# A change to a kernel

A Trainium2 kernel in raw Bass. Each change is traced through the code before it is run; then its result is given, and at the end why.

## The inputs

From the reference program:

~~~python
kernel_name = 'mk_seq_preln_d1_jaxref_r4_24ad5a'
_drawn_inputs = setup_inputs
def setup_inputs(seed: int=0):
    np.random.seed(seed)
    _w = jnp.asarray
    def _L0_attn_setup():
        import jax, jax.numpy as jnp
        import numpy as np
        import math
        DIM = 256
        NUM_HEADS = 16
        HEAD_DIM = DIM // NUM_HEADS
        MAX_BIAS = 8.0
        SCALE = HEAD_DIM ** (-0.5)
        def _alibi_slopes(n):
            def pow2(n):
                start = 2.0 ** (-2.0 ** (-(math.log2(n) - 3)))
                return [start * start ** i for i in range(n)]
            if math.log2(n).is_integer():
                return pow2(n)
            c = 2 ** math.floor(math.log2(n))
            return pow2(c) + _alibi_slopes(2 * c)[0::2][:n - c]
        def _rotate_half(t):
            t1, t2 = jnp.split(t, 2, axis=-1)
            return jnp.concatenate([-t2, t1], axis=-1)
        key = jax.random.key(seed)
        k1, k2, k3, k4 = jax.random.split(key, 4)
        B, N, C = (2, 512, DIM)
        x = jax.random.normal(k1, (B, N, C), dtype=jnp.float32)
        qkv_w = jax.random.normal(k2, (3 * C, C), dtype=jnp.float32) * C ** (-0.5)
        proj_w = jax.random.normal(k3, (C, C), dtype=jnp.float32) * C ** (-0.5)
        proj_b = jax.random.normal(k4, (C,), dtype=jnp.float32) * 0.01
        slopes = jnp.asarray(np.array(_alibi_slopes(NUM_HEADS), dtype=np.float32))
        return {'x': x, 'qkv_w': qkv_w, 'proj_w': proj_w, 'proj_b': proj_b, 'slopes': slopes}
    _L0_attn_in = _L0_attn_setup()
    def _L0_ffn_setup():
        import jax, jax.numpy as jnp
        import numpy as np
        key = jax.random.key(seed)
        k1, k2, k3, k4, k5 = jax.random.split(key, 5)
        d_in, d_out, r = (256, 256, 32)
        x = jax.random.normal(k1, (8, 2048, d_in), dtype=jnp.float32)
        W = jax.random.normal(k2, (d_out, d_in), dtype=jnp.float32) * (1.0 / np.sqrt(d_in))
        b = jax.random.normal(k3, (d_out,), dtype=jnp.float32) * 0.01
        V_r = jax.random.normal(k4, (d_in, r), dtype=jnp.float32) * (1.0 / np.sqrt(d_in))
        C = jax.random.normal(k5, (d_out, r), dtype=jnp.float32) * (1.0 / np.sqrt(r))
        return {'x': x, 'W': W, 'b': b, 'V_r': V_r, 'C': C}
    _L0_ffn_in = _L0_ffn_setup()
    _d = {'L0_attn_x': _L0_attn_in['x'], 'L0_attn_qkv_w': _L0_attn_in['qkv_w'], 'L0_attn_proj_w': _L0_attn_in['proj_w'], 'L0_attn_proj_b': _L0_attn_in['proj_b'], 'L0_attn_slopes': _L0_attn_in['slopes'], 'L0_ffn_W': _L0_ffn_in['W'], 'L0_ffn_b': _L0_ffn_in['b'], 'L0_ffn_V_r': _L0_ffn_in['V_r'], 'L0_ffn_C': _L0_ffn_in['C']}
    _x0 = _d['L0_attn_x']
    _d['L0_attn_x'] = jax.random.normal(jax.random.fold_in(jax.random.key(seed), 1), (32, 512, 256), dtype=_x0.dtype)
    del _x0
    return _d
def setup_inputs(seed=0):
    import zlib
    import numpy as np
    out = dict(_drawn_inputs(seed))
    spreads = {}
    factors = {'L0_attn_proj_b': 6.307, 'L0_ffn_b': 8.0}
    for name, (base, spread) in spreads.items():
        noise = np.random.default_rng([zlib.crc32(name.encode()), seed]).standard_normal(out[name].shape)
        drawn = base * np.exp(spread * noise) if base else spread * noise
        out[name] = jnp.asarray(drawn.astype(out[name].dtype))
    for name, factor in factors.items():
        out[name] = (out[name] * factor).astype(out[name].dtype)
    return out
~~~

## The kernel

This version passes the check below. Parts that the changes do not touch are left out, as marked.

~~~python
from contextlib import ExitStack
import numpy as np
import concourse.bass as bass
from concourse import mybir
F32 = mybir.dt.float32
F32R = mybir.dt.float32r
ALU = mybir.AluOpType
ACT = mybir.ActivationFunctionType
P = 128
NB, N, C = 32, 512, 256
H, D = 16, 16
T = N // P
KC = C // P
HG = 4
G = H // HG
NH = NB * H
R_LORA = 32
MAX_BIAS = 8.0
SCALE = float(D) ** -0.5
EPS = 1e-5
LOWEST = -3.0e38
PARTS = 3
BIAS_ROWS = 4 * (T - 1)
HALF = P // 2
QUARTERS, QUARTER = 4, 32
STEP = PARTS + 1
BIAS_ROW = PARTS
M_ROW = BIAS_ROW + STEP * BIAS_ROWS
M_ROWS = D - BIAS_ROWS
PAIRS = 4
FREE = (T - 1) * P
U_W = FREE + H * N
T_LAG, PV_LAG = 11, 12
QK_BEGIN = (-12, -9, -5, -2)
FIRST_SLOT = -21
END_SLOT = (NB - 1) * H + 45
# ... lines 37 to 41 left out
    def rows(first, second):
        a = np.stack([first.T, second.T], 0)
        return np.broadcast_to(a[None, :, :, None, :], (2, 2, D // 2, PAIRS, N)).reshape(P, N).astype(f)
    q = np.arange(P, dtype=f)[:, None]
    before = np.minimum(np.arange(P, dtype=f)[None, :] - q, 0).astype(f)
# ... lines 47 to 59 left out
    def spread(a):
        return np.broadcast_to(a[None, :, None, :], (2, D, PAIRS, a.shape[-1])).reshape(P, -1)
# ... lines 62 to 75 left out
def layer(nc, x, qkv_w, proj_w, proj_b, slopes, w, wb, v_r, c_r, consts, out):
    ctx = ExitStack()
    with ctx:
        def sb(name, shape, dt=F32):
            return ctx.enter_context(nc.sbuf_tensor(name, shape, dt))
        def ps(name, shape, dt=F32):
            return ctx.enter_context(nc.psum_tensor(name, shape, dt))
        def sem(name):
            return ctx.enter_context(nc.semaphore(name))
# ... lines 85 to 95 left out
        minus_half = sb("minus_half", [P, T])
        eps = sb("eps", [P, T])
        ones = sb("ones", [P, 1])
        spread_den = sb("spread_den", [P, KC, T, P])
        no_max = spread_den[T * H:T * H + M_ROWS, 0, :, :].rearrange("x t p -> x (t p)")
        slope_of_row = sb("slope_of_row", [P, 2])
        pick = sb("pick", [P, 2 + 2 * PAIRS + 1])
        x_in = sb("x_in", [P, T, C])
        x2t = x_in[:, :, :].rearrange("p a b -> p (a b)").rearrange("p (k n) -> p k n", k=KC)
        stats = sb("stats", [P, 2, T, 6])
        mean_var = sb("mean_var", [P, 2, T, 2])
        var_eps = sb("var_eps", [P, 2, T])
        rstd = sb("rstd", [P, 2, T])
        x_hat = sb("x_hat", [P, T, C])
        y = x_hat
        xt = sb("xt", [P, KC, N])
        raw = sb("raw", [P, N])
        rope_a = sb("rope_a", [P, 2, N])
        rope_b = sb("rope_b", [P, 2, N])
        swapped = sb("swapped", [P, 2, N])
# ... lines 116 to 128 left out
        x1 = sb("x1", [P, T, C])
        x_hat2 = sb("x_hat2", [P, T, C])
# ... lines 131 to 133 left out
        ps_misc = ps("ps_misc", [P, 512])
# ... lines 135 to 142 left out
        slope_step = sem("slope_step")
        alibi_done = sem("alibi_done")
        rows_done = sem("rows_done")
        rows_placed = sem("rows_placed")
        max_cleared = sem("max_cleared")
        x_loaded = sem("x_loaded")
        bn_done, bn_done2 = sem("bn_done"), sem("bn_done2")
        aggr_done, aggr_done2 = sem("aggr_done"), sem("aggr_done2")
        veps_done, veps_done2 = sem("veps_done"), sem("veps_done2")
        rstd_done, rstd_done2 = sem("rstd_done"), sem("rstd_done2")
        centred, centred2 = sem("centred"), sem("centred2")
        xhat_done, xhat_done2 = sem("xhat_done"), sem("xhat_done2")
        xt_done = sem("xt_done")
        raw_done = sem("raw_done")
        turned_done = sem("turned_done")
        rope_done = sem("rope_done")
        swap_done = sem("swap_done")
# ... lines 160 to 181 left out
        x1_done = sem("x1_done")
        x1_biased = sem("x1_biased")
        x2t_done = sem("x2t_done")
        y_done = sem("y_done")
        stored = sem("stored")
# ... lines 187 to 196 left out
        before = wld2[:, 1152:1152 + P]
# ... lines 198 to 226 left out
        full_at, misc_free = {}, []
        def batch_at(slot, begin):
            b, off = divmod(slot - begin, H)
            return b if off == 0 and 0 <= b < NB else None
        def group_at(slot, begin):
            gg, off = divmod(slot - begin, HG)
            return gg if off == 0 and 0 <= gg < NB * G else None
        def half_at(slot, begin):
            hb, off = divmod(slot - begin, 8)
            return hb if off == 0 and 0 <= hb < 2 * NB else None
        def chunk_at(slot, after):
            for c, begin in enumerate(QK_BEGIN):
                b = batch_at(slot, begin + after)
                if b is not None:
                    return 4 * b + c
            return None
        def head_at(slot, begin):
            return slot - begin if 0 <= slot - begin < NH else None
        def operand(n, s):
            b, h = divmod(n, H)
            f, i, r = h // 8, h % 8 // 2, h % 2
            return at[r * HALF:(r + 1) * HALF, b % 2, f, i, s, :]
        def chunk_of(cc):
            b, c = divmod(cc, 4)
            return b, c // 2, c % 2
        def tensor_program():
            pe = nc.tensor
            def misc_bank():
                if misc_free:
                    emptied, count = misc_free[-1]
                    pe.wait_ge(emptied, count)
                return ps_misc[:, :]
            def misc_filled(matmul, name, emptied, count):
                matmul.then_inc(misc_full, 1)
                misc_free.append((emptied, count))
                full_at[name] = len(misc_free)
            def turn_tokens(kind, b, kc, src, ready, ready_count, done):
                bank = misc_bank()
                pe.wait_ge(ready, ready_count)
                for t in range(T):
                    ins = pe.transpose(bank[:, t * P:(t + 1) * P], src[:, t, kc * P:(kc + 1) * P], ident[:, :])
                misc_filled(ins, (kind, b, kc), done, KC * b + kc + 1)
            def project_qk(cc, kc, bank):
                b, f, s = chunk_of(cc)
                if kc == 0 and cc % 4 == 0:
                    pe.wait_ge(xt_done, KC * (b + 1))
                for q in range(QUARTERS):
                    col = s * C + f * P + q * QUARTER
                    ins = pe.matmul(bank[q * QUARTER:(q + 1) * QUARTER, :], wqkv_t[:, kc, col:col + QUARTER],
                                    xt[:, kc, :], start=(kc == 0), stop=(kc == KC - 1), skip_group_check=True)
                if kc == KC - 1:
                    misc_filled(ins, ("qk", cc), raw_done, cc + 1)
            def linear(half, bank, kind, b, u, src, weight, ready, ready_count, done):
                if u == 0 and half == 0:
                    pe.wait_ge(ready, ready_count)
                t = 2 * u + half
                for kc in range(KC):
                    for q in range(QUARTERS):
                        tok = t * P + q * QUARTER
                        ins = pe.matmul(bank[q * QUARTER:(q + 1) * QUARTER, half * C:(half + 1) * C],
                                        src[:, kc, tok:tok + QUARTER], weight[:, kc, :],
                                        start=(kc == 0), stop=(kc == KC - 1), skip_group_check=True)
                if half == 1:
                    misc_filled(ins, (kind, b, u), done, 2 * b + u + 1)
            def max_scores(n, t):
# ... lines 292 to 300 left out
                pe.matmul(ps_s[:, t % 2, :], operand(n, 0)[:, t * P:(t + 1) * P], operand(n, 1),
                          start=True, stop=True).then_inc(s_done, 1)
            def exp_scores(n, j):
                if n % 8 == 0 and j == 0:
                    pe.wait_ge(max_placed, 32 * (n // 8 + 1))
                if j % 2 == 0 and n:
                    pe.wait_ge(exp_done, 2 * n + j // 2 - 1)
                pe.matmul(ps_t[:, j, :], operand(n, 1)[:, j * P:(j + 1) * P], operand(n, 0),
                          start=True, stop=True).then_inc(t_done, 1)
            def weighted_values(n, j):
                gg, hh = divmod(n, HG)
                b, h = divmod(n, H)
                if h == 0 and j == 0:
                    pe.wait_ge(v_staged, 2 * (b + 1))
                if hh == 0 and j == 0 and gg:
                    pe.wait_ge(o_copied, gg)
                if j % 2 == 0:
                    pe.wait_ge(exp_done, 2 * n + j // 2 + 1)
                for t in range(T):
                    ins = pe.matmul(ps_o[32 * t:32 * t + D + 1, hh, :], v_one[:, b % 2, j, h, :],
                                    pt[:, h % 2, j, t * P:(t + 1) * P], start=(j == 0), stop=(j == T - 1),
                                    skip_group_check=True)
                if j == T - 1:
                    ins.then_inc(pv_done, 1)
            def max_rows(hb):
                bank = misc_bank()
                pe.wait_ge(max_split, hb + 1)
                for t in range(T):
                    ins = pe.transpose(bank[0:2 * 8, t * P:(t + 1) * P], max2[:, t, :], ident[:, :])
                misc_filled(ins, ("max", hb), max_turned, hb + 1)
            def spread_denominators(b, kc):
                bank = misc_bank()
                if kc == 0:
                    pe.wait_ge(den_done, 2 * b + 2)
                for t in range(T):
                    for q in range(QUARTERS):
                        ins = pe.matmul(bank[q * QUARTER:(q + 1) * QUARTER, t * P:(t + 1) * P],
                                        spread_den[:, kc, t, q * QUARTER:(q + 1) * QUARTER], den[:, :],
                                        start=True, stop=True, skip_group_check=True)
                misc_filled(ins, ("den", b, kc), attn_done, KC * b + kc + 1)
# ... lines 341 to 344 left out
            for a in range(2):
                ins = pe.transpose(flat_o[0:R_LORA, C + a * P:C + (a + 1) * P], cr_nat[:, a, :], ident[:, :])
            ins.then_inc(prepared, 1)
            for kc in range(KC):
                for a in range(6):
                    pe.transpose(flat_t[:, (kc * 6 + a) * P:(kc * 6 + a + 1) * P],
                                 wq_nat[:, a, kc * P:(kc + 1) * P], ident[:, :])
            for kc in range(KC):
                for a in range(2):
                    ins = pe.transpose(ps_s[:, kc, a * P:(a + 1) * P], proj_turn[:, a, kc, :], ident[:, :])
            ins.then_inc(weights_turned, 1)
            pe.wait_ge(prepared, 2)
            for kc in range(KC):
                for a in range(2):
# ... lines 359 to 361 left out
                    ins = pe.matmul(dst, w_nat[:, a, kc * P:(kc + 1) * P], ident[:, :], start=False, stop=True)
            ins.then_inc(prepared, 1)
            pe.wait_ge(prepared, 5)
            pe.wait_ge(act_weights, 1)
            for slot in range(FIRST_SLOT, END_SLOT):
# ... lines 367 to 379 left out
                for half in range(2):
# ... lines 381 to 387 left out
                            bank = misc_bank()
                        linear(half, bank, *lin)
                    if cc is not None:
                        if half == 0:
                            bank = misc_bank()
                        project_qk(cc, half, bank)
                    for kc in range(KC):
                        b = batch_at(slot, (-16, -15)[kc])
                        if b is not None and half == 0:
                            turn_tokens("xt", b, kc, x_hat, xhat_done, b + 1, xt_done)
                    b = batch_at(slot, 38)
                    if b is not None:
                        turn_tokens("x2t", b, half, x_hat2, xhat_done2, b + 1, x2t_done)
                    if hb is not None and half == 1:
                        max_rows(hb)
                    if nv is not None:
                        weighted_values(nv, 2 * half)
                        weighted_values(nv, 2 * half + 1)
                    b = batch_at(slot, 31)
                    if b is not None:
                        spread_denominators(b, half)
        def vector_program():
            dve = nc.vector
            def slope_parts():
                steps = [0]
                def then(instruction):
                    steps[0] += 1
                    instruction.then_inc(slope_step, 1)
                    dve.wait_ge(slope_step, steps[0])
                then(dve.tensor_scalar(slope8[:, :], slope8[:, :], MAX_BIAS, None, ALU.mult))
                for f in range(2):
                    mine = slope_of_row[:, f:f + 1]
                    then(dve.tensor_tensor_reduce(picked, pick[:, 2:2 + 2 * PAIRS], slope8[:, 8 * f:8 * f + 8], 1.0, 0.0,
                                                  ALU.mult, ALU.add, mine))
                    then(dve.tensor_tensor(mine, mine, pick[:, 2 + 2 * PAIRS:], ALU.add))
                dve.tensor_copy(q_placed, q_rows)
                for f in range(2):
                    then(dve.tensor_scalar(k_whole[f], k_rows, slope_of_row[:, f:f + 1], None, ALU.mult))
                    then(dve.tensor_copy(k_high[f].bitcast(F32R), k_whole[f]))
                    then(dve.tensor_tensor(k_whole[f], k_whole[f], k_high[f], ALU.subtract))
                    then(dve.tensor_scalar(k_high[f], k_high[f], pick[:, 0:1], None, ALU.mult))
                    dve.scalar_tensor_tensor(out=k_placed[f], in0=k_whole[f], scalar=pick[:, 1:2], in1=k_high[f],
                                             op0=ALU.mult, op1=ALU.add).then_inc(rows_done, 1)
            def ln_stats(b, src, ln, bn, tokens):
                for t in tokens:
                    ins = dve.bn_stats(stats[:, ln, t, :], src[:, t, :])
                if T - 1 in tokens:
                    ins.then_inc(bn, 1)
            def ln_mean_var(b, ln, bn, aggr):
                dve.wait_ge(bn, b + 1)
                dve.nop(nofuse=True)
                for t in range(T):
                    ins = dve.bn_aggr(mean_var[:, ln, t, :], stats[:, ln, t, :])
                ins.then_inc(aggr, 1)
            def row_maximum(n, t):
                hb, hh = divmod(n, 8)
                h, k = n % H, T * n + t
                if hh == 0 and t == 0 and hb >= 2:
                    dve.wait_ge(max_split, hb - 1)
                if n < H and t == 0:
                    dve.wait_ge(alibi_done, h + 1)
                dve.wait_ge(s_done, k + 1)
                dve.nop(nofuse=True)
                off = FREE + h * N - t * P
                dve.tensor_tensor_reduce(junk[:, t % 2, :], ps_s[:, t % 2, :], alibi[:, off:off + N], 1.0, LOWEST,
                                         ALU.add, ALU.max, row_max[:, hb % 2, t, hh:hh + 1]).then_inc(max_done, 1)
            def diagonal_bias(n, pair):
                h = n % H
                dve.wait_ge(t_done, T * n + 2 * pair + 2)
                whole = ps_t[:, :, :]
                blocks = bass.AP(whole.tensor, whole.offset + 2 * pair * (N + P), [[T * N, P], [N + P, 2], [1, P]])
                table = diag[:, :].rearrange("p (o q) -> p o q", o=1).broadcast_to([P, 2, P])
                dve.scalar_tensor_tensor(out=blocks, in0=table, scalar=slope8[:, h:h + 1], in1=blocks,
                                         op0=ALU.mult, op1=ALU.add).then_inc(diag_done, 1)
            def denominators(b, half):
                if half == 0:
                    dve.wait_ge(den_placed, 16 * G * (b + 1))
                mine = slice(half * HALF, (half + 1) * HALF)
                dve.reciprocal(den[0:T * H, mine], den[0:T * H, mine]).then_inc(den_done, 1)
            def divide(b, kc):
                dve.wait_ge(misc_full, full_at["den", b, kc])
                if kc == 0:
                    dve.wait_ge(num_placed, 16 * T * G * (b + 1))
                    if b:
                        dve.wait_ge(x1_done, 2 * b)
                dve.tensor_tensor(attn_t[:, kc, :], ps_misc[:, :], num[:, kc, :], ALU.mult).then_inc(attn_done, 1)
            def add_linear(kind, b, u, dst, other, other_ready, done):
                dve.wait_ge(misc_full, full_at[kind, b, u])
                if u == 0:
                    dve.wait_ge(other_ready, b + 1)
                bank = ps_misc[:, :]
                two = slice(2 * u, 2 * u + 2)
                dve.tensor_tensor(dst[:, two, :], bank.rearrange("p (t c) -> p t c", t=2),
                                  other[:, two, :], ALU.add).then_inc(done, 1)
            dve.memset(minus_half[:, :], -0.5)
            dve.memset(eps[:, :], EPS)
            dve.memset(ones[:, :], 1.0)
            dve.memset(spread_den[T * H:P, :, :, :], 0.0)
            dve.memset(den[T * H:P, :], 0.0)
            dve.wait_ge(x_loaded, 16)
            ln_stats(0, x_in, 0, bn_done, range(T))
            ln_mean_var(0, 0, bn_done, aggr_done)
            dve.wait_ge(rows_loaded, 16 * len(rows))
            slope_parts()
            dve.wait_ge(weights_loaded, 16 * len(weights))
            for a in range(2):
                for kc in range(KC):
                    for g in range(2):
# ... lines 496 to 498 left out
                        ins = dve.tensor_copy(dst, src)
            ins.then_inc(proj_ordered, 1)
            dve.wait_ge(prepared, 1)
            dve.tensor_copy(vc_t, flat_o[0:R_LORA, :]).then_inc(prepared, 1)
# ... lines 503 to 516 left out
            for slot in range(FIRST_SLOT, END_SLOT):
# ... lines 518 to 521 left out
                for h in range(H):
                    if slot == h // 4 - 13:
                        dve.tensor_scalar(alibi[:, FREE + h * N:FREE + h * N + P], before, slope8[:, h:h + 1],
                                          None, ALU.mult).then_inc(alibi_done, 1)
                for half in range(2):
                    if n is not None:
                        row_maximum(n, 2 * half)
                        row_maximum(n, 2 * half + 1)
                    if nt is not None:
                        diagonal_bias(nt, half)
                    b = batch_at(slot, 31)
                    if b is not None:
                        divide(b, half)
                    for u in range(2):
                        b = batch_at(slot, 34 + u)
                        if b is not None and half == 1:
                            add_linear("proj", b, u, x1, x_res, res_biased, x1_done)
                        b = batch_at(slot, 35 + u)
                        if b is not None and half == 0:
                            dve.wait_ge(x1_done, 2 * b + u + 1)
                            ln_stats(b, x1, 1, bn_done2, (2 * u, 2 * u + 1))
                        if b is not None and half == 0 and u == 1:
                            ln_mean_var(b, 1, bn_done2, aggr_done2)
                        b = batch_at(slot, 41 + u)
                        if b is not None and half == 1:
                            add_linear("ffn", b, u, y, y, x1_biased, y_done)
                    b = batch_at(slot, -19)
                    if b:
                        if half == 0:
                            dve.wait_ge(x_loaded, 16 * (b + 1))
                            ln_stats(b, x_in, 0, bn_done, (0, 1))
                        else:
                            ln_stats(b, x_in, 0, bn_done, (2, 3))
                            ln_mean_var(b, 0, bn_done, aggr_done)
                    b = batch_at(slot, 30)
                    if b is not None:
                        denominators(b, half)
        def scalar_program():
            act = nc.scalar
            def copy_turned(kind, b, kc, dst, done):
                act.wait_ge(misc_full, full_at[kind, b, kc])
                act.copy(dst[:, kc, :], ps_misc[:, :]).then_inc(done, 1)
            def place_v(b, u):
                act.wait_ge(misc_full, full_at["v", b, u])
                if b >= 2:
                    act.wait_ge(pv_done, H * (b - 1))
                dst = v_one[:, b % 2, 2 * u:2 * u + 2, :, :].rearrange("p t h e -> p (t h) e")[:, :, 0:D]
                act.copy(dst, ps_misc[:, :].rearrange("p (x d) -> p x d", d=D)).then_inc(v_staged, 1)
            def place_max(hb, r):
                b, f = divmod(hb, 2)
                row = r * HALF + M_ROW
                dst = at[row:row + STEP + 1:STEP, b % 2, f, :, 0, :]
                act.wait_ge(max_turned, hb + 1)
                act.dma_start(dst.bitcast(F32), max_t[8 * r:8 * r + 8, :].bitcast(F32)).then_inc(max_placed, 16)
            def exponentials(n, pair):
                h = n % H
                act.wait_ge(diag_done, 2 * n + pair + 1)
                if pair == 0 and n >= 2:
                    act.wait_ge(pv_done, n - 1)
                act.activation(pt[:, h % 2, 2 * pair:2 * pair + 2, :], ps_t[:, 2 * pair:2 * pair + 2, :],
                               ACT.Exp).then_inc(exp_done, 1)
            act.wait_ge(weights_turned, 1)
            act.copy(proj_t[:, 1, :], ps_s[:, 1, 0:C]).then_inc(act_weights, 1)
            for slot in range(FIRST_SLOT, END_SLOT):
                nt = head_at(slot, T_LAG)
                for kc in range(KC):
                    b = batch_at(slot, (-16, -15)[kc])
                    if b is not None:
                        copy_turned("xt", b, kc, xt, xt_done)
                bx = batch_at(slot, 38)
                if bx is not None:
                    act.wait_ge(xhat_done, min(bx + 4, NB))
                    copy_turned("x2t", bx, 0, x2t, x2t_done)
                if nt is not None:
                    exponentials(nt, 0)
                hb = half_at(slot, 9)
                if hb is not None:
                    place_max(hb, 1)
                hb = half_at(slot, 8)
                if hb is not None:
                    act.wait_ge(misc_full, full_at["max", hb])
                    if hb:
                        act.wait_ge(max_placed, 32 * hb)
                    act.copy(max_t[:, :], ps_misc[0:2 * 8, :]).then_inc(max_turned, 1)
                cc = chunk_at(slot, 0)
                if cc is not None:
                    act.wait_ge(misc_full, full_at["qk", cc])
                    if cc:
                        act.wait_ge(rope_done, cc)
                    act.copy(raw[:, :], ps_misc[:, :]).then_inc(raw_done, 1)
                for u in range(2):
                    b = batch_at(slot, -4 + u)
                    if b is not None:
                        place_v(b, u)
                if bx is not None:
                    copy_turned("x2t", bx, 1, x2t, x2t_done)
                gg = group_at(slot, PV_LAG + 3)
                if gg is not None:
                    act.wait_ge(pv_done, HG * (gg + 1))
                    if gg:
                        act.wait_ge(num_placed, 16 * T * gg)
                        act.wait_ge(den_placed, 16 * gg)
                    act.copy(o_sb[:, :, :], ps_o[:, :, :]).then_inc(o_copied, 1)
                if nt is not None:
                    exponentials(nt, 1)
                if hb is not None:
                    place_max(hb, 0)
                hb = half_at(slot, -6)
                if hb is not None:
                    act.wait_ge(qk_done, 2 * hb + 2)
                    if hb:
                        act.wait_ge(stacked, 16 * PARTS * hb)
                    for s in range(2):
                        act.copy(halves[:, s, 0, :], rope_a[:, s, :]).then_inc(high_done, 1)
        def pool_program():
            pool = nc.gpsimd
            def over_channels(column):
                return column.rearrange("p (t o) -> p t o", o=1).broadcast_to([P, T, C])
            def inverse_deviation(b, ln, aggr, veps, rs):
                pool.wait_ge(aggr, b + 1)
                pool.tensor_tensor(var_eps[:, ln, :], mean_var[:, ln, :, 1], eps[:, :], ALU.add).then_inc(veps, 1)
                pool.wait_ge(veps, b + 1)
                pool.tensor_tensor(rstd[:, ln, :], var_eps[:, ln, :], minus_half[:, :], ALU.pow).then_inc(rs, 1)
            def normalise(b, src, dst, ln, rs, mid, done):
                pool.wait_ge(rs, b + 1)
                pool.tensor_tensor(dst[:, :, :], src[:, :, :], over_channels(mean_var[:, ln, :, 0]),
                                   ALU.subtract).then_inc(mid, 1)
                pool.wait_ge(mid, b + 1)
                pool.tensor_tensor(dst[:, :, :], dst[:, :, :], over_channels(rstd[:, ln, :]),
                                   ALU.mult).then_inc(done, 1)
            def over_tokens(bias):
                return bias[:, :].rearrange("p (o c) -> p o c", o=1).broadcast_to([P, T, C])
            def split_max(hb):
                pool.wait_ge(max_done, 8 * T * (hb + 1))
                if hb:
                    pool.wait_ge(max_turned, hb)
                one = ones[:, :].rearrange("p (a b c) -> p a b c", a=1, b=1).broadcast_to([P, T, 2, PAIRS])
                src = row_max[:, hb % 2, :, :].rearrange("p t (i r) -> p t r i", r=2)
                dst = max2[:, :, :].rearrange("p t (r e i) -> p t r e i", r=2, e=2)
                pool.tensor_tensor(dst[:, :, :, 0, :].bitcast(F32R), src, one, ALU.mult).then_inc(max_high, 1)
                pool.wait_ge(max_high, hb + 1)
                pool.tensor_tensor(dst[:, :, :, 1, :], src, dst[:, :, :, 0, :], ALU.subtract).then_inc(max_split, 1)
            pool.memset(v_one[:, :, :, :, :], 1.0)
            inverse_deviation(0, 0, aggr_done, veps_done, rstd_done)
            normalise(0, x_in, x_hat, 0, rstd_done, centred, xhat_done)
            pool.memset(alibi[:, :], 0.0).then_inc(cleared, 1)
            pool.wait_ge(tables_loaded, 16 * len(tables))
            for slot in range(FIRST_SLOT, END_SLOT):
                hb = half_at(slot, 8)
                if hb is not None:
                    split_max(hb)
                b = batch_at(slot, -18)
                if b:
                    inverse_deviation(b, 0, aggr_done, veps_done, rstd_done)
                    if b >= 4:
                        pool.wait_ge(stored, 16 * (b - 3))
                    elif b:
                        pool.wait_ge(xt_done, KC * b)
                    normalise(b, x_in, x_hat, 0, rstd_done, centred, xhat_done)
                b = batch_at(slot, 36)
                if b is not None:
                    inverse_deviation(b, 1, aggr_done2, veps_done2, rstd_done2)
                    normalise(b, x1, x_hat2, 1, rstd_done2, centred2, xhat_done2)
                cc = chunk_at(slot, 1)
                if cc is not None:
                    hb, q_or_k = divmod(cc, 2)
                    pool.wait_ge(raw_done, cc + 1)
                    if hb:
                        pool.wait_ge(swap_done, 64 * hb)
# ... lines 691 to 703 left out
                if hb is not None:
                    for s in range(2):
                        pool.wait_ge(high_done, 2 * hb + s + 1)
                        pool.tensor_tensor(halves[:, s, 1, :], rope_a[:, s, :], halves[:, s, 0, :].bitcast(F32),
                                           ALU.subtract).then_inc(low_done, 1)
                b = batch_at(slot, 38)
                if b is not None:
                    if b + 3 < NB:
                        pool.wait_ge(xt_done, KC * (b + 4))
                    else:
                        pool.wait_ge(stored, 16 * b)
                    pool.tensor_tensor(y[:, :, :], x1[:, :, :], over_tokens(ffn_bias), ALU.add) \
                        .then_inc(x1_biased, 1)
# ... lines 717 to 721 left out
        def sync_program():
            sp = nc.sync
            def stack(hb, part, q_low, k_low):
                b, f = divmod(hb, 2)
                whole = halves[:, :, :, :]
                src = bass.AP(whole.tensor, whole.offset + q_low * N,
                              [[4 * N, P], [(2 + k_low - q_low) * N, 2], [1, N]]).bitcast(F32)
                sp.dma_start(at[part::STEP, b % 2, f, :, :, :].bitcast(F32).rearrange("x i s n -> x (i s) n"), src) \
                    .then_inc(stacked, 16)
            def clear_max(b):
                zeros = no_max.rearrange("x (o n) -> x o n", o=1).broadcast_to([M_ROWS, KC * PAIRS, N])
                for r in range(2):
                    row = r * HALF + M_ROW
                    dst = at[row:(r + 1) * HALF:STEP, b % 2, :, :, 0, :].bitcast(F32)
                    sp.dma_start(dst.rearrange("x f i n -> x (f i) n"), zeros).then_inc(max_cleared, 16)
            def place_fourth_rows():
                fourth = at[BIAS_ROW::STEP, :, :, :, :, :].bitcast(F32)
                sp.wait_ge(rows_done, 1)
                sp.dma_start(fourth[:, :, :, :, 0, :].rearrange("x b f i n -> x (b f i) n"),
                             q_placed.bitcast(F32).rearrange("x (o n) -> x o n", o=1)
                             .broadcast_to([2 * D, 2 * KC * PAIRS, N])).then_inc(rows_placed, 16)
                for f in range(2):
                    sp.wait_ge(rows_done, f + 1)
                    for buf in range(2):
                        sp.dma_start(fourth[:, buf, f, :, 1, :], k_placed[f].bitcast(F32)).then_inc(rows_placed, 16)
            sp.dma_start(x_in[:, :, :], x[0].rearrange("(t p) c -> p t c", p=P)).then_inc(x_loaded, 16)
            for dst, src in rows:
                sp.dma_start(dst, src).then_inc(rows_loaded, 16)
            for dst, src in weights:
                sp.dma_start(dst, src).then_inc(weights_loaded, 16)
            for slot in range(FIRST_SLOT, END_SLOT):
                b = batch_at(slot, -21)
                if b:
                    sp.wait_ge(xhat_done, b)
                    if b >= 4:
                        sp.wait_ge(y_done, 2 * (b - 3))
                    sp.dma_start(x_in[:, :, :], x[b].rearrange("(t p) c -> p t c", p=P)).then_inc(x_loaded, 16)
                if slot == FIRST_SLOT:
                    for dst, src in tables:
                        sp.dma_start(dst, src).then_inc(tables_loaded, 16)
                if slot == FIRST_SLOT + 1:
                    place_fourth_rows()
                b = batch_at(slot, 44)
                if b is not None:
                    sp.wait_ge(y_done, 2 * (b + 1))
                    sp.dma_start(out[b].rearrange("(t p) c -> p t c", p=P), y[:, :, :]).then_inc(stored, 16)
                b = batch_at(slot, 22)
                if b is not None:
                    if b:
                        sp.wait_ge(x1_done, 2 * b)
                    sp.dma_start(x_res[:, :, :], x[b].rearrange("(t p) c -> p t c", p=P)).then_inc(res_loaded, 16)
                gg = group_at(slot, PV_LAG + 4)
# ... lines 774 to 793 left out
                if hb is not None:
# ... lines 795 to 803 left out
                    stack(hb, 2, 0, 1)
            sp.wait_ge(stored, 16 * NB)
        tensor_program()
        vector_program()
# ... lines 808 to 810 left out
_INS = ["L0_attn_x", "L0_attn_qkv_w", "L0_attn_proj_w", "L0_attn_proj_b", "L0_attn_slopes",
        "L0_ffn_W", "L0_ffn_b", "L0_ffn_V_r", "L0_ffn_C"]
def kernel(**inputs):
# ... lines 814 to 819 left out
    for name in _INS:
        a = _np.ascontiguousarray(inputs[name])
        arrays[f"in_{name}_dram"] = a
        args.append(nc.dram_tensor(f"in_{name}_dram", a.shape, _mybir.dt.from_np(a.dtype),
                                   kind="ExternalInput").ap())
    for name, a in shape_constants().items():
        a = _np.ascontiguousarray(a)
        arrays[f"const_{name}_dram"] = a
        consts[name] = nc.dram_tensor(f"const_{name}_dram", a.shape, _mybir.dt.from_np(a.dtype),
                                      kind="ExternalInput").ap()
    out = nc.dram_tensor("out_dram", (NB, N, C), _mybir.dt.float32, kind="ExternalOutput").ap()
# ... lines 831 to 834 left out
~~~

## The check

Each version is built for the chip and then run in the instruction-level simulator with its race detector on. The run must end, and the outputs must be finite and agree with the reference within bounds. A version can fail by a data race, a semaphore race, a deadlock, NaN or inf, wrong values, a read of memory that it has not written, or a refusal by the build. The simulator fills memory that was never written with NaN and refuses most reads of bytes that still belong to an earlier tile.

## Change 1, to the kernel above

~~~diff
--- before.py
+++ after.py
@@ -16,6 +16,7 @@
 NH = NB * H
 R_LORA = 32
 MAX_BIAS = 8.0
+ROOT_C = float(C) ** 0.5
 SCALE = float(D) ** -0.5
 EPS = 1e-5
 LOWEST = -3.0e38
@@ -102,10 +103,11 @@
         pick = sb("pick", [P, 2 + 2 * PAIRS + 1])
         x_in = sb("x_in", [P, T, C])
         x2t = x_in[:, :, :].rearrange("p a b -> p (a b)").rearrange("p (k n) -> p k n", k=KC)
-        stats = sb("stats", [P, 2, T, 6])
-        mean_var = sb("mean_var", [P, 2, T, 2])
+        minus_mean = sb("minus_mean", [P, 2, T])
+        squares = sb("squares", [P, 2, T])
         var_eps = sb("var_eps", [P, 2, T])
         rstd = sb("rstd", [P, 2, T])
+        shift = sb("shift", [P, 2, T])
         x_hat = sb("x_hat", [P, T, C])
         y = x_hat
         xt = sb("xt", [P, KC, N])
@@ -146,11 +148,12 @@
         rows_placed = sem("rows_placed")
         max_cleared = sem("max_cleared")
         x_loaded = sem("x_loaded")
-        bn_done, bn_done2 = sem("bn_done"), sem("bn_done2")
-        aggr_done, aggr_done2 = sem("aggr_done"), sem("aggr_done2")
+        constants = sem("constants")
+        mean_done, mean_done2 = sem("mean_done"), sem("mean_done2")
+        squares_done, squares_done2 = sem("squares_done"), sem("squares_done2")
         veps_done, veps_done2 = sem("veps_done"), sem("veps_done2")
         rstd_done, rstd_done2 = sem("rstd_done"), sem("rstd_done2")
-        centred, centred2 = sem("centred"), sem("centred2")
+        shift_done, shift_done2 = sem("shift_done"), sem("shift_done2")
         xhat_done, xhat_done2 = sem("xhat_done"), sem("xhat_done2")
         xt_done = sem("xt_done")
         raw_done = sem("raw_done")
@@ -391,21 +394,20 @@
                         if half == 0:
                             bank = misc_bank()
                         project_qk(cc, half, bank)
-                    for kc in range(KC):
-                        b = batch_at(slot, (-16, -15)[kc])
-                        if b is not None and half == 0:
-                            turn_tokens("xt", b, kc, x_hat, xhat_done, b + 1, xt_done)
+                    b = batch_at(slot, -15)
+                    if b is not None:
+                        turn_tokens("xt", b, half, x_hat, xhat_done, b + 1, xt_done)
                     b = batch_at(slot, 38)
                     if b is not None:
                         turn_tokens("x2t", b, half, x_hat2, xhat_done2, b + 1, x2t_done)
                     if hb is not None and half == 1:
                         max_rows(hb)
+                    b = batch_at(slot, 31)
+                    if b is not None:
+                        spread_denominators(b, half)
                     if nv is not None:
                         weighted_values(nv, 2 * half)
                         weighted_values(nv, 2 * half + 1)
-                    b = batch_at(slot, 31)
-                    if b is not None:
-                        spread_denominators(b, half)
         def vector_program():
             dve = nc.vector
             def slope_parts():
@@ -428,17 +430,6 @@
                     then(dve.tensor_scalar(k_high[f], k_high[f], pick[:, 0:1], None, ALU.mult))
                     dve.scalar_tensor_tensor(out=k_placed[f], in0=k_whole[f], scalar=pick[:, 1:2], in1=k_high[f],
                                              op0=ALU.mult, op1=ALU.add).then_inc(rows_done, 1)
-            def ln_stats(b, src, ln, bn, tokens):
-                for t in tokens:
-                    ins = dve.bn_stats(stats[:, ln, t, :], src[:, t, :])
-                if T - 1 in tokens:
-                    ins.then_inc(bn, 1)
-            def ln_mean_var(b, ln, bn, aggr):
-                dve.wait_ge(bn, b + 1)
-                dve.nop(nofuse=True)
-                for t in range(T):
-                    ins = dve.bn_aggr(mean_var[:, ln, t, :], stats[:, ln, t, :])
-                ins.then_inc(aggr, 1)
             def row_maximum(n, t):
                 hb, hh = divmod(n, 8)
                 h, k = n % H, T * n + t
@@ -479,14 +470,8 @@
                 two = slice(2 * u, 2 * u + 2)
                 dve.tensor_tensor(dst[:, two, :], bank.rearrange("p (t c) -> p t c", t=2),
                                   other[:, two, :], ALU.add).then_inc(done, 1)
-            dve.memset(minus_half[:, :], -0.5)
-            dve.memset(eps[:, :], EPS)
-            dve.memset(ones[:, :], 1.0)
             dve.memset(spread_den[T * H:P, :, :, :], 0.0)
             dve.memset(den[T * H:P, :], 0.0)
-            dve.wait_ge(x_loaded, 16)
-            ln_stats(0, x_in, 0, bn_done, range(T))
-            ln_mean_var(0, 0, bn_done, aggr_done)
             dve.wait_ge(rows_loaded, 16 * len(rows))
             slope_parts()
             dve.wait_ge(weights_loaded, 16 * len(weights))
@@ -527,8 +512,6 @@
                     if n is not None:
                         row_maximum(n, 2 * half)
                         row_maximum(n, 2 * half + 1)
-                    if nt is not None:
-                        diagonal_bias(nt, half)
                     b = batch_at(slot, 31)
                     if b is not None:
                         divide(b, half)
@@ -536,23 +519,11 @@
                         b = batch_at(slot, 34 + u)
                         if b is not None and half == 1:
                             add_linear("proj", b, u, x1, x_res, res_biased, x1_done)
-                        b = batch_at(slot, 35 + u)
-                        if b is not None and half == 0:
-                            dve.wait_ge(x1_done, 2 * b + u + 1)
-                            ln_stats(b, x1, 1, bn_done2, (2 * u, 2 * u + 1))
-                        if b is not None and half == 0 and u == 1:
-                            ln_mean_var(b, 1, bn_done2, aggr_done2)
                         b = batch_at(slot, 41 + u)
                         if b is not None and half == 1:
                             add_linear("ffn", b, u, y, y, x1_biased, y_done)
-                    b = batch_at(slot, -19)
-                    if b:
-                        if half == 0:
-                            dve.wait_ge(x_loaded, 16 * (b + 1))
-                            ln_stats(b, x_in, 0, bn_done, (0, 1))
-                        else:
-                            ln_stats(b, x_in, 0, bn_done, (2, 3))
-                            ln_mean_var(b, 0, bn_done, aggr_done)
+                    if nt is not None:
+                        diagonal_bias(nt, half)
                     b = batch_at(slot, 30)
                     if b is not None:
                         denominators(b, half)
@@ -560,7 +531,38 @@
             act = nc.scalar
             def copy_turned(kind, b, kc, dst, done):
                 act.wait_ge(misc_full, full_at[kind, b, kc])
-                act.copy(dst[:, kc, :], ps_misc[:, :]).then_inc(done, 1)
+                act.activation(dst[:, kc, :], ps_misc[:, :], ACT.Copy, scale=ROOT_C).then_inc(done, 1)
+            def take_mean(b, t, src, dst, ln, means):
+                act.activation(dst[:, t, :], src[:, t, :], ACT.Copy, scale=-1.0 / C,
+                               accum_out=minus_mean[:, ln, t:t + 1]).then_inc(means, 1)
+            def take_squares(b, t, src, dst, ln, means, done):
+                act.wait_ge(means, T * b + t + 1)
+                act.activation(dst[:, t, :], src[:, t, :], ACT.Square, bias=minus_mean[:, ln, t:t + 1],
+                               accum_out=squares[:, ln, t:t + 1]).then_inc(done, 1)
+            def normalise(b, t, src, dst, ln, shifts, done):
+                act.wait_ge(shifts, b + 1)
+                ins = act.activation(dst[:, t, :], src[:, t, :], ACT.Identity, bias=shift[:, ln, t:t + 1],
+                                     scale=rstd[:, ln, t:t + 1])
+                if t == T - 1:
+                    ins.then_inc(done, 1)
+            def mean1(b, t):
+                if t == 0:
+                    act.wait_ge(x_loaded, 16 * (b + 1))
+                    if b >= 4:
+                        act.wait_ge(stored, 16 * (b - 3))
+                take_mean(b, t, x_in, x_hat, 0, mean_done)
+            def squares1(b, t):
+                take_squares(b, t, x_in, x_hat, 0, mean_done, squares_done)
+            def normalise1(b, t):
+                normalise(b, t, x_in, x_hat, 0, shift_done, xhat_done)
+            def mean2(b, t):
+                if t % 2 == 0:
+                    act.wait_ge(x1_done, 2 * b + t // 2 + 1)
+                take_mean(b, t, x1, x_hat2, 1, mean_done2)
+            def squares2(b, t):
+                take_squares(b, t, x1, x_hat2, 1, mean_done2, squares_done2)
+            def normalise2(b, t):
+                normalise(b, t, x1, x_hat2, 1, shift_done2, xhat_done2)
             def place_v(b, u):
                 act.wait_ge(misc_full, full_at["v", b, u])
                 if b >= 2:
@@ -580,18 +582,50 @@
                     act.wait_ge(pv_done, n - 1)
                 act.activation(pt[:, h % 2, 2 * pair:2 * pair + 2, :], ps_t[:, 2 * pair:2 * pair + 2, :],
                                ACT.Exp).then_inc(exp_done, 1)
+            for t in range(T):
+                mean1(0, t)
+            for t in range(T):
+                squares1(0, t)
+            for t in range(T):
+                normalise1(0, t)
             act.wait_ge(weights_turned, 1)
             act.copy(proj_t[:, 1, :], ps_s[:, 1, 0:C]).then_inc(act_weights, 1)
             for slot in range(FIRST_SLOT, END_SLOT):
                 nt = head_at(slot, T_LAG)
-                for kc in range(KC):
-                    b = batch_at(slot, (-16, -15)[kc])
-                    if b is not None:
-                        copy_turned("xt", b, kc, xt, xt_done)
-                bx = batch_at(slot, 38)
+                b = batch_at(slot, -19)
+                if b:
+                    mean1(b, 0)
+                    mean1(b, 1)
+                b = batch_at(slot, -18)
+                if b:
+                    squares1(b, 1)
+                    mean1(b, 2)
+                b = batch_at(slot, -17)
+                if b:
+                    squares1(b, 2)
+                    squares1(b, 3)
+                b = batch_at(slot, -16)
+                if b:
+                    normalise1(b, 2)
+                    normalise1(b, 3)
+                bx = batch_at(slot, -15)
                 if bx is not None:
-                    act.wait_ge(xhat_done, min(bx + 4, NB))
-                    copy_turned("x2t", bx, 0, x2t, x2t_done)
+                    copy_turned("xt", bx, 0, xt, xt_done)
+                b = batch_at(slot, 35)
+                if b is not None:
+                    mean2(b, 0)
+                    mean2(b, 1)
+                b = batch_at(slot, 36)
+                if b is not None:
+                    mean2(b, 2)
+                    mean2(b, 3)
+                b = batch_at(slot, 37)
+                if b is not None:
+                    normalise2(b, 0)
+                    normalise2(b, 1)
+                b2 = batch_at(slot, 38)
+                if b2 is not None:
+                    copy_turned("x2t", b2, 0, x2t, x2t_done)
                 if nt is not None:
                     exponentials(nt, 0)
                 hb = half_at(slot, 9)
@@ -614,7 +648,31 @@
                     if b is not None:
                         place_v(b, u)
                 if bx is not None:
-                    copy_turned("x2t", bx, 1, x2t, x2t_done)
+                    copy_turned("xt", bx, 1, xt, xt_done)
+                if b2 is not None:
+                    copy_turned("x2t", b2, 1, x2t, x2t_done)
+                b = batch_at(slot, -19)
+                if b:
+                    squares1(b, 0)
+                b = batch_at(slot, -18)
+                if b:
+                    mean1(b, 3)
+                b = batch_at(slot, -17)
+                if b:
+                    normalise1(b, 0)
+                    normalise1(b, 1)
+                b = batch_at(slot, 35)
+                if b is not None:
+                    squares2(b, 0)
+                    squares2(b, 1)
+                b = batch_at(slot, 36)
+                if b is not None:
+                    squares2(b, 2)
+                    squares2(b, 3)
+                b = batch_at(slot, 37)
+                if b is not None:
+                    normalise2(b, 2)
+                    normalise2(b, 3)
                 gg = group_at(slot, PV_LAG + 3)
                 if gg is not None:
                     act.wait_ge(pv_done, HG * (gg + 1))
@@ -624,6 +682,7 @@
                     act.copy(o_sb[:, :, :], ps_o[:, :, :]).then_inc(o_copied, 1)
                 if nt is not None:
                     exponentials(nt, 1)
+                hb = half_at(slot, 8)
                 if hb is not None:
                     place_max(hb, 0)
                 hb = half_at(slot, -6)
@@ -635,20 +694,13 @@
                         act.copy(halves[:, s, 0, :], rope_a[:, s, :]).then_inc(high_done, 1)
         def pool_program():
             pool = nc.gpsimd
-            def over_channels(column):
-                return column.rearrange("p (t o) -> p t o", o=1).broadcast_to([P, T, C])
-            def inverse_deviation(b, ln, aggr, veps, rs):
-                pool.wait_ge(aggr, b + 1)
-                pool.tensor_tensor(var_eps[:, ln, :], mean_var[:, ln, :, 1], eps[:, :], ALU.add).then_inc(veps, 1)
+            def deviation(b, ln, ready, veps, rs, done):
+                pool.wait_ge(ready, T * (b + 1))
+                pool.tensor_tensor(var_eps[:, ln, :], squares[:, ln, :], eps[:, :], ALU.add).then_inc(veps, 1)
                 pool.wait_ge(veps, b + 1)
                 pool.tensor_tensor(rstd[:, ln, :], var_eps[:, ln, :], minus_half[:, :], ALU.pow).then_inc(rs, 1)
-            def normalise(b, src, dst, ln, rs, mid, done):
                 pool.wait_ge(rs, b + 1)
-                pool.tensor_tensor(dst[:, :, :], src[:, :, :], over_channels(mean_var[:, ln, :, 0]),
-                                   ALU.subtract).then_inc(mid, 1)
-                pool.wait_ge(mid, b + 1)
-                pool.tensor_tensor(dst[:, :, :], dst[:, :, :], over_channels(rstd[:, ln, :]),
-                                   ALU.mult).then_inc(done, 1)
+                pool.tensor_tensor(shift[:, ln, :], minus_mean[:, ln, :], rstd[:, ln, :], ALU.mult).then_inc(done, 1)
             def over_tokens(bias):
                 return bias[:, :].rearrange("p (o c) -> p o c", o=1).broadcast_to([P, T, C])
             def split_max(hb):
@@ -661,27 +713,24 @@
                 pool.tensor_tensor(dst[:, :, :, 0, :].bitcast(F32R), src, one, ALU.mult).then_inc(max_high, 1)
                 pool.wait_ge(max_high, hb + 1)
                 pool.tensor_tensor(dst[:, :, :, 1, :], src, dst[:, :, :, 0, :], ALU.subtract).then_inc(max_split, 1)
+            pool.memset(minus_half[:, :], -0.5)
+            pool.memset(eps[:, :], C * EPS)
+            pool.memset(ones[:, :], 1.0).then_inc(constants, 1)
             pool.memset(v_one[:, :, :, :, :], 1.0)
-            inverse_deviation(0, 0, aggr_done, veps_done, rstd_done)
-            normalise(0, x_in, x_hat, 0, rstd_done, centred, xhat_done)
+            pool.wait_ge(constants, 1)
+            deviation(0, 0, squares_done, veps_done, rstd_done, shift_done)
             pool.memset(alibi[:, :], 0.0).then_inc(cleared, 1)
             pool.wait_ge(tables_loaded, 16 * len(tables))
             for slot in range(FIRST_SLOT, END_SLOT):
                 hb = half_at(slot, 8)
                 if hb is not None:
                     split_max(hb)
-                b = batch_at(slot, -18)
+                b = batch_at(slot, -17)
                 if b:
-                    inverse_deviation(b, 0, aggr_done, veps_done, rstd_done)
-                    if b >= 4:
-                        pool.wait_ge(stored, 16 * (b - 3))
-                    elif b:
-                        pool.wait_ge(xt_done, KC * b)
-                    normalise(b, x_in, x_hat, 0, rstd_done, centred, xhat_done)
-                b = batch_at(slot, 36)
-                if b is not None:
-                    inverse_deviation(b, 1, aggr_done2, veps_done2, rstd_done2)
-                    normalise(b, x1, x_hat2, 1, rstd_done2, centred2, xhat_done2)
+                    deviation(b, 0, squares_done, veps_done, rstd_done, shift_done)
+                b = batch_at(slot, 37)
+                if b is not None:
+                    deviation(b, 1, squares_done2, veps_done2, rstd_done2, shift_done2)
                 cc = chunk_at(slot, 1)
                 if cc is not None:
                     hb, q_or_k = divmod(cc, 2)
@@ -761,7 +810,7 @@
                         sp.dma_start(dst, src).then_inc(tables_loaded, 16)
                 if slot == FIRST_SLOT + 1:
                     place_fourth_rows()
-                b = batch_at(slot, 44)
+                b = batch_at(slot, 43)
                 if b is not None:
                     sp.wait_ge(y_done, 2 * (b + 1))
                     sp.dma_start(out[b].rearrange("(t p) c -> p t c", p=P), y[:, :, :]).then_inc(stored, 16)
~~~

### Trace

1. Hunks in order.
 - ROOT_C = 16.0 is added.
 - `stats` and `mean_var` give way to `minus_mean`, `squares` and `shift`, each [P, 2, T].
 - The bn, aggr and centred semaphores give way to `constants`, mean, squares and shift ones.
 - PE: both "xt" turns go to slot -15, one per half. `spread_denominators` moves ahead of `weighted_values`.
 - DVE: bn work and three constant memsets go. `diagonal_bias` moves after `divide` and `add_linear`.
 - ACT: takes mean, squares and normalise for both norms. `copy_turned` scales by ROOT_C. The `xhat_done` wait before x2t goes. `hb` is recomputed.
 - Pool: `deviation` replaces two functions, and constants are memset there.
 - SP: the store moves from slot 44 to 43.

2. Arithmetic. `take_mean` accumulates sum(-x/256) = -mean. `take_squares` accumulates sum((x-mean)^2). Pool forms (sum + C*EPS)^-0.5 = rstd/16, and shift = -mean*rstd/16. Identity gives x*scale + bias = normalised/16. `copy_turned`, used only for "xt" and "x2t", multiplies by 16. The values agree. The Trainium skill on ScalarE gives func(scale*in + bias), [128,1] pointer operands and an accumulator output, so the operand forms are legal; all are fp32 in SBUF or a PSUM read.

3. Space and count. 256 bytes go and 96 arrive per partition. Six semaphores go and seven arrive; part of the list is unprinted, but the growth is one.

4. Does each new statistic have a writer completed before its read? Batch 1: slot -3 does mean t=0,1 (`mean_done` 5, 6) and late squares t=0, waiting for 5. Slot -2: squares t=1 waits for 6, then mean t=2, late mean t=3. Slot -1: squares t=2,3 wait for 7 and 8. Pool at slot -1 waits `squares_done` 8, then `veps` 2, `rs` 2, then raises `shift_done` to 2. ACT normalises 0,1 late in slot -1 after `shift_done` 2, and 2,3 in slot 0; t=3 raises `xhat_done`, last in order. Batch 0 runs 4, 4, 1 before the loop. Batch 31 has the same pattern at 477..480. Norm 2 runs at 16b+35..37, with waits 4b+1..4b+4. Every same-engine read-after-write has a wait.

5. Can the next batch overwrite statistics in use? ACT rewrites `minus_mean` and `squares` only after it waited for `shift_done` b+1, so Pool has read them. Pool rewrites `rstd` and `shift` after `squares_done` 4(b+2), which ACT raises behind the normalise of batch b on its FIFO queue. Closed both ways.

6. x_hat as scratch, also `y`. mean1(b,0) at 16b-19 writes over batch b-1, whose turns ran at 16b-31; ACT waited for their `misc_full` in `copy_turned`. For b>=4, `stored` 16*(b-3) says y of batch b-4 has left. Batch 4: slot 45 needs stored 16; SP stores batch 0 at slot 43 after `y_done` 2, from DVE slot 42. Conversely, Pool writes y(b) at 16b+38 after `xt_done` 2(b+4), batch b+3's copy at 16b+33. For b=0 that is 8. b=28 needs 64, the total. b=29..31 wait `stored` 16b, with all turns already ordered by b=28. And y(b) after store(b-1) for b<29: mean1(b+3) waited `stored` 16b, and `xt_done` carries it.

7. The removed `act.wait_ge(xhat_done, min(bx + 4, NB))`: x2t aliases x_in. x2t(b) is written at 16b+38. The only reader of x_in is now ACT itself, whose last read for batch b+3 is at 16b+32. ACT has also waited for misc_full of the "xt" turns, which wait `xhat_done`. The DMA for batch b+4 at 16b+43 waits `y_done` 2(b+1), after the ffn matmuls read x2t(b). The dropped wait is redundant.

8. x1 and x_hat2. mean2 t=0 waits `x1_done` 2b+1, and t=2 waits 2b+2 at slot 16b+36, after DVE's u=1 at 16b+35. Pool's read of x1 at 16b+38 formerly leaned on `aggr_done2`; now it follows `squares_done2`, which follows x1_done. DVE's next x1 write at 16b+50 follows the ffn add, whose matmuls needed `x2t_done`, behind normalise2 on ACT. x_hat2 is rewritten after ACT waited for both x2t turns.

9. One misc bank: can the moved turns collide? Users by slot mod 16 visible from consumers: max 0 and 8, xt 1, proj 2 and 3, qk 4, 7, 11, 14, x2t 6, ffn 9 and 10, v 12 and 13, den 15. Each slot has one kind, so fill order and drain order agree. At xt, half 1 waits `xt_done` 2b+1, raised by ACT early in the slot; ACT's second copy comes after exponentials(nt,0), whose scores PE emits for half 0. The part of PE's slot body that emits scores is unprinted. xt itself, rewritten at 16b-15, was last read for batch b-1 at 16b-18, and ACT drained that chunk.

10. Does moving `diagonal_bias` behind `divide` form a cycle? At slot 31 DVE does row_maximum, then waits for den (0,0). PE fills it after `den_done` 2, from DVE slot 30, and now before `weighted_values`. Half 1 needs `attn_done` 1, from the first divide. exp_scores j=2 needs `exp_done` 2n, the previous head. weighted_values concerns head nt-1. Nothing points to the delayed diagonal add of the same half. proj and ffn adds wait for fills that PE issues ahead of weighted_values.

11. ACT waiting for Pool within one slot: slot 16b+37 needs Pool's deviation, which precedes Pool's `chunk_at(slot, 1)` block and needs only ACT's slot 36. Slot 16b-17 needs squares from early in that slot. Neither loops back. Pool's unprinted lines cannot be checked, but the deviation calls sit ahead of them within the slot.

12. Constants and neighbours. Pool writes minus_half, eps and ones, then waits `constants` 1 before reading; printed readers are all on Pool. v_one's memset precedes the deviation that raises `shift_done`, so ACT's place_v remains behind it. spread_den's memset still precedes slope_parts and `rows_done`. The recomputed `hb = half_at(slot, 8)` equals its former value. The store at 43 sits after the x_in load and shares its y_done wait.

13. Weighing: no fault was found. The riskiest access is ACT scribbling means and squares into x_hat, which is also y; `act.wait_ge(stored, 16 * (b - 3))` and Pool's `xt_done` wait close it. Residual risk lies in unprinted PE, Pool and SP lines and the builder's view of accumulator outputs. The forecast is a pass.

Verdict before the run: it passes the check (chance of passing: 86 in 100).

### Result

The version passed the check. It also gave the right result on a Trainium2 chip.

## Why change 1 passed

A near version failed with a data race:

~~~text
RaceCondition: Single-core race (core 0)
READ(eps) without proper synchronization with prior op WRITE(eps) which is DVE instruction #2, but this READ is only synchronized with DVE instructions through #0.
Prior Instruction I-23596 : DVE Memset out=[dt.float32@eps_set:[[4, 128], [1, 4]]] mode=Const constant=992462252 
Current Instruction I-38557 :  PL TensorTensor wait:S[squares_done]>=4 out=[dt.float32@var_eps_set:[[8, 128], [1, 4]]] in=[dt.float32@squares_set:[[8, 128], [1, 4]], dt.float32@eps_set:[[4, 128], [1, 4]]] op=AluOpType.add  update:S[veps_done]++1
~~~

From that version to this one:

~~~diff
--- before.py
+++ after.py
@@ -149,4 +149,5 @@
         max_cleared = sem("max_cleared")
         x_loaded = sem("x_loaded")
+        constants = sem("constants")
         mean_done, mean_done2 = sem("mean_done"), sem("mean_done2")
         squares_done, squares_done2 = sem("squares_done"), sem("squares_done2")
@@ -470,7 +471,4 @@
                 dve.tensor_tensor(dst[:, two, :], bank.rearrange("p (t c) -> p t c", t=2),
                                   other[:, two, :], ALU.add).then_inc(done, 1)
-            dve.memset(minus_half[:, :], -0.5)
-            dve.memset(eps[:, :], C * EPS)
-            dve.memset(ones[:, :], 1.0)
             dve.memset(spread_den[T * H:P, :, :, :], 0.0)
             dve.memset(den[T * H:P, :], 0.0)
@@ -716,5 +714,9 @@
                 pool.wait_ge(max_high, hb + 1)
                 pool.tensor_tensor(dst[:, :, :, 1, :], src, dst[:, :, :, 0, :], ALU.subtract).then_inc(max_split, 1)
+            pool.memset(minus_half[:, :], -0.5)
+            pool.memset(eps[:, :], C * EPS)
+            pool.memset(ones[:, :], 1.0).then_inc(constants, 1)
             pool.memset(v_one[:, :, :, :, :], 1.0)
+            pool.wait_ge(constants, 1)
             deviation(0, 0, squares_done, veps_done, rstd_done, shift_done)
             pool.memset(alibi[:, :], 0.0).then_inc(cleared, 1)
~~~

The easiest place to break is the set of constants that Pool reads. In the old kernel DVE wrote `minus_half`, `eps` and `ones`, then ran the batch 0 statistics and raised `aggr_done`. Pool's first read stood behind `pool.wait_ge(aggr, b + 1)`, so that wait also covered the memsets. The change removes the DVE statistics. Pool's first wait on another engine becomes `squares_done`, which ACT raises after waiting only for `x_loaded` and its own `mean_done`, with no DVE work behind it.

The near version left the memsets on DVE. Its message names that pair: I-38557 on Pool reads `eps` after `S[squares_done]>=4`, while the write I-23596 is DVE instruction #2 and the read is synchronised only through #0. `minus_half`, read by the next Pool instruction, likely had the same gap (not run separately).

This version puts the three memsets on Pool. `ones` carries `.then_inc(constants, 1)`, and `pool.wait_ge(constants, 1)` stands before `deviation(0, 0, ...)`. The memsets and the reads start at partition 0, so each Q7 core reads what it wrote itself, and the wait orders them as well. The rule comes from the message: a read must be synchronised with the prior write, and a wait on a third engine that never waited for the writer does not do that.

The trace in hindsight. Step 12 decided it: it names the three writes, the `constants` wait and the Pool readers. It does not say which old wait had covered the DVE memsets, namely `aggr_done`. Step 13 ranks the scratch use of `x_hat` as riskiest, though the near version failed on `eps`.



Steps 9, 11 and 13 leave doubts on left-out PE, Pool and SP lines. The pass settles them for the simulator, and the separate right result on the chip shows no harm there. It also settles the doubt about accumulator outputs. Steps 4 to 8, on the statistics, `x_hat`, `x_in` and `x1`, recount correctly and agree with the clean run.

To carry over. When a computation moves from one engine to another, list every buffer that the old engine's semaphore also covered by program order, here the memset constants. Then find for each a wait that still reaches its writer before the first read.
